# A change to a kernel

A Trainium2 kernel in raw Bass. Each change is traced through the code before it is run; then its result is given, and at the end why.

## The inputs

The reference program's inputs, by name, type and shape:

~~~text
x: float32 [4, 256, 256]
ctx_2048: float32 [4, 64, 256]
itok_BxS_0_1023: int32 [4, 256]
L0_xattn_ln_w: float32 [256]
L0_xattn_ln_b: float32 [256]
L0_xattn_wq: float32 [2048, 256]
L0_xattn_wq_scale: float32 []
L0_xattn_q_in_scale: float32 [256]
L0_xattn_wqx: float32 [2048, 256]
L0_xattn_wqx_scale: float32 []
L0_xattn_qx_in_scale: float32 [256]
L0_xattn_wk: float32 [1024, 256]
L0_xattn_wk_scale: float32 []
L0_xattn_k_in_scale: float32 [256]
L0_xattn_wv: float32 [1024, 256]
L0_xattn_wv_scale: float32 []
L0_xattn_v_in_scale: float32 [256]
L0_xattn_w_kv_x: float32 [2048, 256]
L0_xattn_qln_w: float32 [128]
L0_xattn_qln_b: float32 [128]
L0_xattn_kln_w: float32 [128]
L0_xattn_kln_b: float32 [128]
L0_xattn_qxln_w: float32 [128]
L0_xattn_qxln_b: float32 [128]
L0_xattn_kxln_w: float32 [128]
L0_xattn_kxln_b: float32 [128]
L0_xattn_wproj: float32 [256, 4096]
L0_xattn_proj_w_scale: float32 []
L0_xattn_proj_in_scale: float32 []
L0_xattn_proj_smooth: float32 [4096]
L0_ffn_gate_weight: float32 [32, 256]
L0_ffn_gate_up_proj: float32 [32, 192, 256]
L0_ffn_down_proj: float32 [32, 256, 96]
L0_ffn_similarity: float32 [32, 32]
L1_xattn_W_kvc: float32 [256, 64]
L1_xattn_W_dq: float32 [256, 96]
L1_xattn_W_uq: float32 [96, 2048]
L1_xattn_W_qr: float32 [96, 1024]
L1_xattn_W_uk: float32 [64, 2048]
L1_xattn_W_kr: float32 [64, 64]
L1_xattn_W_uv: float32 [64, 2048]
L1_xattn_W_o: float32 [2048, 256]
L1_ffn_wq_gate: int32 [704, 256]
L1_ffn_s_gate: float32 [704]
L1_ffn_wq_up: int32 [704, 256]
L1_ffn_s_up: float32 [704]
L1_ffn_wq_down: int32 [256, 704]
L1_ffn_s_down: float32 [256]
~~~

## The kernel

This version passes the check below. Parts that the changes do not touch are left out, as marked.

~~~python
from contextlib import ExitStack
import concourse.bass as bass
from concourse import mybir
import numpy as np
ALU = mybir.AluOpType
ACT = mybir.ActivationFunctionType
F32 = mybir.dt.float32
FR = mybir.dt.float32r
BF = mybir.dt.bfloat16
U16 = mybir.dt.uint16
U32 = mybir.dt.uint32
I32 = mybir.dt.int32
# ... lines 13 to 15 left out
STEPS = 16
PARTS = (2, 0, 1)
P2ORDER = (4, 0, 1, 2, 3)
QORDER = [(h, i) for h in range(4) for i in (2, 3, 0, 1)]
SEG = [[(0, 0, 512, 0)], [(1, 512, 512, 0)], [(2, 1024, 256, 0), (3, 1280, 256, 256)]]
# ... lines 21 to 26 stand in the diff
        self.at = {k: by * (i + 1) for i, k in enumerate(keys)}
class Once:
    def __init__(self, e, banks=None):
        self.e, self.banks, self.seen = e, banks, {}
    def wait_ge(self, sem, value):
        if self.seen.get(sem.name, 0) < value:
            self.e.wait_ge(sem, value)
            self.seen[sem.name] = value
    def filled(self, key):
        b, n = self.banks.ended[key]
        self.wait_ge(self.banks.full[b], n)
        return b
# ... lines 39 to 41 left out
class Steps:
    def __init__(self, sem):
        self.sem, self.n = sem, 0
    def up(self):
        self.n += 1
        return self.n
def weave(*gens):
    gens = list(gens)
    while gens:
        for g in list(gens):
            try:
                next(g)
            except StopIteration:
                gens.remove(g)
def chain(*gens):
    for g in gens:
        yield from g()
# ... lines 59 to 79 stand in the diff
        gp = s // 4
        if 0 <= n - 3 < len(units):
            do("values", *units[n - 3])
        if 0 <= n - 2 < len(units):
            do("turn", *units[n - 2])
        if n < len(units):
# ... lines 86 to 98 stand in the diff
        if s % 4 == 0 and 0 < s < STEPS and k == 2:
            do("kt", gp)
        if s % 4 == 0 and 0 < s < STEPS and k == 3:
# ... lines 102 to 175 left out
class Banks:
    def __init__(self, nc, ctx):
        self.full = [ctx.enter_context(nc.semaphore(f"full{b}")) for b in range(8)]
        self.free = [ctx.enter_context(nc.semaphore(f"free{b}")) for b in range(8)]
        self.n, self.m = [0] * 8, [0] * 8
        self.at, self.ended = {}, {}
    def fill(self, key, b, counted=True):
        self.n[b] += 1
        self.m[b] += counted
        self.at[key], self.ended[key] = (b, self.n[b]), (b, self.m[b])
    def ring(self, keys, banks, counted=True):
        for i, key in enumerate(keys):
# ... lines 188 to 192 left out
def program(nc, A, out):
    ctx = ExitStack()
    with ctx:
        def sb(name, shape, dt, c=ctx):
            return c.enter_context(nc.sbuf_tensor(name, shape, dt))
        def sem(name):
            return ctx.enter_context(nc.semaphore(name))
        def count(name, keys, by=1):
            return Count(nc, ctx, name, keys, by)
# ... lines 202 to 206 left out
        mv = sb("mv", [128, 8, 2], F32)
        rs = sb("rs", [128, 8], F32)
        xn = sb("xn", [128, 8, 256], F32)
        wst = [sb(f"wst{i}", [128, 2, 256], F32) for i in range(3)]
        nt = sb("nt", [128, 8], F32)
        xq = [sb(f"xq{i}", [128, 2, 1024], FR) for i in range(4)]
        WH = sb("WH", [128, 2, 1536], FR)
        WL = sb("WL", [128, 2, 1536], FR)
        dst_ = [sb(f"dst{i}", [128, 256], F32) for i in range(2)]
        wdq = sb("l_wdq", [128, 2, 96], F32)
        wkvc = sb("l_wkvc", [128, 2, 64], F32)
        wkr = sb("l_wkr", [64, 2, 128], F32)
        tb_ = sb("l_tb", [128, 512 + 128 + 64], F32)
        KA = sb("l_KA", [128, 256], F32)
        K2 = sb("l_K2", [128, 256], F32)
        kt = sb("l_kt", [128, 2, 256], F32)
        KZ = sb("l_KZ", [128, 4, 2, 64], F32)
        BDK = sb("l_BDK", [128, 4, 128], F32)
        c0 = ExitStack()
        with c0:
            vec = sb("vec", [128, 12], F32, c0)
# ... lines 228 to 236 left out
            nmr = sb("nmr", [128, 8], F32, c0)
            yb = sb("yb0", [128, 2, 512], BF, c0)
            fb = sb("fb0", [128, 2, 512], BF, c0)
            PH = sb("PH", [128, 8, 256], FR, c0)
            PL = sb("PL", [128, 8, 256], FR, c0)
# ... lines 242 to 249 left out
            vx = sb("vx", [128, 4, 256], F32, c0)
# ... lines 251 to 303 left out
        with c2:
            fsc = sb("f_sc", [128, 12 + 256], F32, c2)
            with ExitStack() as cl:
# ... lines 307 to 313 left out
                QA = [sb(f"l_QA{i}", [128, 16, 256], F32, cl) for i in range(2)]
                QB = [sb(f"l_QB{i}", [128, 8, 256], F32, cl) for i in range(2)]
# ... lines 316 to 318 left out
            fsg = [sb(f"f_sg{i}", [128, 512], F32, c2) for i in range(3)]
# ... lines 320 to 325 stand in the diff
            return [flat(W)[:, j % 6 * 512:j % 6 * 512 + 512].rearrange("p (g k m) -> p g k m", g=2, k=2) for W in (WH, WL)]
        def dn_of(j):
            return [flat(xq[z])[:, j % 8 * 256:j % 8 * 256 + 256] for z in (2, 3)]
        B = Banks(nc, ctx)
        two = lambda s, k: [("values", s, k)] if k < 4 else [("values", s, k, 0), ("values", s, k, 1)]
        for key, b in ((("ln", 0), 3), (("ln", 1), 4), (("kx", 0), 5), (("vx", 0), 6), (("ln", 2), 7), (("ln", 3), 7)):
# ... lines 332 to 367 left out
        exped_x = count("exped_x", range(STEPS))
        normed = count("normed", units)
        rounded = count("rounded", [(s, z) for s in range(STEPS) for z in range(2)])
# ... lines 371 to 378 stand in the diff
        scaled_q = count("scaled_q", [(s, h) for s in range(STEPS) for h in NORMED])
        scaled_x = count("scaled_x", range(4))
        w_lo = count("w_lo", [(0, j) for j in (4, 5, 0, 1, 2, 3)] +
                     [(gp, 2 * PARTS[q] + i) for gp in range(1, 4) for q in range(3) for i in range(2)])
        p_hi = count("p_hi", [(gp, p) for gp in range(4) for p in range(4)])
        p_lo = count("p_lo", [(gp, p) for gp in range(4) for p in range(4)])
# ... lines 385 to 407 left out
        ft_hi = count("ft_hi", range(4))
        f_hi = count("f_hi", FFN)
        f_low = count("f_low", FFN)
# ... lines 411 to 441 stand in the diff
        def staged(key):
            if key[:2] == ("w", 0):
                return (P + PT)[key[2]], w_in[key[2]], 16
            n = wst_n[key]
            return wst[n % 3], wst_in[n % 3], 16 * (n // 3 + 1)
        def consumed(key):
            kind = key[0]
# ... lines 449 to 451 left out
            if kind == "vx":
                b, n = B.ended[key]
# ... lines 454 to 461 stand in the diff
            return c.sem, c.at[key[1]]
        def gu_ready(j):
            return consumed(("gu", j))
        def tensor(e):
# ... lines 466 to 474 left out
            def kx(gp):
                src, landed, value = staged(("kx", gp))
                b = fill(("kx", gp))
                w.wait_ge(landed, value)
# ... lines 479 to 484 left out
            def vx_(gp):
                src, landed, value = staged(("vx", gp))
# ... lines 487 to 502 left out
            def p1(gp, c, j):
# ... lines 504 to 521 left out
            def p2(s, j):
# ... lines 523 to 809 left out
                    "values": values2, "project": project2, "f_turn": f_turn, "f_front": f_front, "f_down": f_down}
# ... lines 811 to 830 stand in the diff
                    t = e.activation(xn[:, c, :], xt[:, c, :], ACT.Identity, scale=rs[:, c:c + 1], bias=nmr[:, c:c + 1])
                t.then_inc(centred.sem, 1)
            def div(n):
                h, i = QORDER[n]
                w.wait_ge(prepared, 1)
                if n > 1:
                    w.wait_ge(quantised.sem, quantised.at[QORDER[n - 2]])
                b = w.filled(("ln", h))
                for k in range(2):
                    t = e.activation(yq[:, n % 2, k, :], PS[:, b, k * 256:(k + 1) * 256], ACT.Identity,
                                     scale=sw[:, i, k:k + 1], bias=sb_[:, i, k:k + 1])
                if i == 1:
                    t.then_inc(free[b], 1)
                else:
                    t.then_inc(divided.sem, 1)
            def take_kx(gp):
                b = w.filled(("kx", gp))
                if gp:
                    w.filled(("kt", gp - 1))
                copy(flat(kraw), PS[:, b, :]).then_inc(free[b], 1)
# ... lines 851 to 860 left out
            def take_p1(gp, c, j):
                n_ = 8 * gp + c
                s = n_ // 2
                b = w.filled(("p1", gp, c, j))
                w.wait_ge(vec_in, 64)
                if s > 1:
                    w.filled(("p2", s - 2, P2ORDER[-1]))
                if s > 3 and j == 2:
                    w.filled(("values", s - 4, 3))
                for sc, w0, n, o in SEG[j]:
                    dst = vr[:, n_ % 8, :] if sc == 3 else raw[:, n_ % 4, w0:w0 + n]
                    t = e.activation(dst, PS[:, b, o:o + n], ACT.Copy, scale=sca[:, sc:sc + 1])
                t.then_inc(free[b], 1)
# ... lines 874 to 878 left out
            def take_p2(s, j):
                b = w.filled(("p2", s, j))
                w.wait_ge(prepared, 2)
                if s > 1:
                    w.filled(("scores", s - 2, 3))
                    w.filled(("scores", s - 2, 4))
                dst = (qT, qT, qxT, qxT, kT)[j][s % 2]
                o, v = (0, 2, 0, 2, 0)[j], (0, 0, 4, 4, 2)[j]
                e.activation(dst[:, o:o + 2, :].rearrange("p a b -> p (a b)"), PS[:, b, :], ACT.Identity,
                             scale=ln8[:, v:v + 1], bias=ln8[:, v + 1:v + 2]).then_inc(free[b], 1)
# ... lines 889 to 910 left out
            def take_values(s, k):
                gp = s // 4
                w.wait_ge(prepared, 2)
                if k < 4:
# ... lines 915 to 917 left out
                    e.activation(yT[:, k, :], PS[:, b, 0:256], ACT.Copy,
                                 scale=ismo[:, 8 * gp + k:8 * gp + k + 1]).then_inc(free[b], 1)
                else:
                    for h in range(2):
# ... lines 922 to 924 left out
                        for g in range(2):
                            j = 4 + 2 * g + h
                            t = e.activation(yT[:, j, :], PS[:, b, g * 256:(g + 1) * 256], ACT.Copy,
# ... lines 928 to 938 stand in the diff
                if j < 6:
                    w.filled(("p1", 3, 7, PARTS[-1]))
# ... lines 941 to 944 left out
                copy(flat(WH)[:, o:o + 512], flat(src)).then_inc(gu_hi.sem, 1)
            def split_x(bb):
                b = w.filled(("xs", bb))
                w.filled(("p1", 3, 7, PARTS[-1]))
# ... lines 949 to 954 stand in the diff
                w.wait_ge(zeroed, 1)
                for o in (0, 64):
                    t = copy(BDK[o:o + 64, :, o:o + 64], PS[o:o + 64, b, 0:256].rearrange("p (a c) -> p a c", a=4))
                t.then_inc(free[b], 1)
                b = w.filled("kr")
                copy(flat(kt), PS[:, b, :]).then_inc(free[b], 1)
                w.wait_ge(turned_k, 1)
                k23 = K2[:].rearrange("p (a t) -> p a t", a=4)
# ... lines 963 to 998 stand in the diff
                gp = s // 4
# ... lines 1000 to 1005 left out
                if s == STEPS and k == 1:
                    take_keys()
# ... lines 1008 to 1014 stand in the diff
                    div(14)
# ... lines 1016 to 1025 stand in the diff
                    load_p(0, 2 * k - 6)
                    load_p(0, 2 * k - 5)
                if s % 4 == 2 and gp < 3 and k == 2:
                    take_kx(gp + 1)
                if s % 4 == 0 and 0 < s < STEPS and k == 2:
                    take_kt(gp)
                if s % 4 == 0 and 0 < s < STEPS and k == 3:
                    take_vx(gp)
# ... lines 1034 to 1042 stand in the diff
                    load_gu(k)
                if s == 16 and k == 0:
                    load_gu(5)
            w.emptied(("o", STEPS - 1))
            def early(j, h):
# ... lines 1048 to 1053 left out
                copy(msg[n % 2][:], PS[:, b, :]).then_inc(free[b], 1)
# ... lines 1055 to 1058 left out
            copy(flat(gh), gst[:]).then_inc(gate_hi, 1)
# ... lines 1060 to 1081 left out
            def split_h(n):
                j, h = MOE[n]
                src = msg[n % 3][:] if j >= NPRE else pre[2 * j + h]
# ... lines 1085 to 1169 left out
        def vector(e):
# ... lines 1171 to 1183 left out
            def ln_steps(bb, n, signal):
                cs, b2 = range(2 * bb, 2 * bb + 2 * n), slice(2 * bb, 2 * bb + 2 * n)
# ... lines 1186 to 1240 left out
            def ln_rest():
                cs = range(2, 8)
                w.wait_ge(x_in[1], 16)
                for c in cs:
                    e.bn_stats(st[:, c, :], xt[:, c, :]).then_inc(dv.sem, 1)
                    t = dv.up()
                    yield
                w.wait_ge(dv.sem, t)
                for c in cs:
                    e.bn_aggr(mv[:, c, :], st[:, c, :]).then_inc(dv.sem, 1)
# ... lines 1251 to 1264 stand in the diff
                w.wait_ge(dv.sem, t)
                e.tensor_scalar(y.bitcast(I32), v.bitcast(I32), 1, None, ALU.logical_shift_right).then_inc(dv.sem, 1)
# ... lines 1267 to 1276 stand in the diff
                    e.tensor_tensor(m, y, y, ALU.mult).then_inc(dv.sem, 1)
                    t = dv.up()
# ... lines 1279 to 1284 left out
                    e.tensor_scalar(m, m, -0.5, 1.5, ALU.mult, ALU.add).then_inc(dv.sem, 1)
# ... lines 1286 to 1292 left out
            def quantise(n):
                h, i = QORDER[n]
                if i == 1:
                    w.emptied(("ln", h))
                else:
                    w.wait_ge(divided.sem, divided.at[h, i])
                if n:
                    w.wait_ge(quantised.sem, quantised.at[QORDER[n - 1]])
                two = lambda v: v[:, 0, :].rearrange("p (a b) -> p a b", a=2)
                yield from quant(yq[:, n % 2, :, :], two(fb), two(yb), xq[i][:, :, h * 256:(h + 1) * 256], quantised.sem)
            counted = {}
            def stats(gp, c, j):
                n = 8 * gp + c
                s = n // 2
                o = s % 2 * 20 + c % 2 * 10
                w.emptied(("p1", gp, c, j))
                if s > 1:
                    w.wait_ge(roots.sem, roots.at[s - 2])
                for h in HEADS[j]:
                    e.bn_stats(st6[:, o + h, :], raw[:, n % 4, h * 128:(h + 1) * 128]).then_inc(dv.sem, 1)
                    counted[s] = dv.up()
                    yield
            def begin_q(s):
# ... lines 1316 to 1349 left out
            def stats_x(gp):
                w.emptied(("kx", gp))
                for i in range(4):
                    e.bn_stats(st6[:, 40 + i, :], kraw[:, i // 2, (i % 2) * 128:(i % 2 + 1) * 128]).then_inc(dv.sem, 1)
                    t = dv.up()
                    yield
                w.wait_ge(dv.sem, t)
                if gp:
                    w.wait_ge(scaled_x.sem, scaled_x.at[gp - 1])
                for i in range(4):
                    e.bn_aggr(mvk[:, i, :], st6[:, 40 + i, :]).then_inc(dv.sem, 1)
                    t = dv.up()
                    yield
                w.wait_ge(dv.sem, t)
                yield from rsqrt_begin(mvk[:, :, 1], rsk[:, :], roots_x.sem)
# ... lines 1365 to 1381 left out
            def norm(s, k):
# ... lines 1383 to 1389 left out
                else:
                    p3 = flat(P_).rearrange("p (j t) -> p j t", t=64)
                    w.wait_ge(exped_x.sem, exped_x.at[s])
                    e.tensor_reduce(m[:, 1, :], p3, X, ALU.add).then_inc(dv.sem, 1)
# ... lines 1394 to 1398 left out
            def round_y(s, z):
# ... lines 1400 to 1403 left out
                else:
# ... lines 1405 to 1414 stand in the diff
                w.wait_ge(projected.sem, projected.at[s, 3])
# ... lines 1416 to 1418 left out
                e.scalar_tensor_tensor(xv, PS[:, b, :], sproj[:, 0:1], xv, ALU.mult, ALU.add).then_inc(free[b], 1)
            def split_x(bb):
# ... lines 1421 to 1423 left out
                e.tensor_tensor(xq[1][:, :, cols], PS[:, b, :].rearrange("p (k t) -> p k t", k=2),
                                xq[0][:, :, cols].bitcast(F32), ALU.subtract).then_inc(free[b], 1)
            def ln_m(bb):
                w.emptied(("o", 12 + bb))
                weave(ln_steps(bb, 1, xn_m.sem))
            ln_first()
            w.wait_ge(vec_in, 64)
            e.reciprocal(ivec[:].rearrange("p a b -> p (a b)"), vec[:, 4:12]).then_inc(dv.sem, 1)
            w.wait_ge(dv.sem, dv.up())
            e.tensor_tensor(sw[:], ivec[:], vec[:, 0:2].unsqueeze(1).to_broadcast([128, 4, 2]), ALU.mult)
            e.tensor_tensor(sb_[:], ivec[:], vec[:, 2:4].unsqueeze(1).to_broadcast([128, 4, 2]), ALU.mult).then_inc(prepared, 1)
            e.reciprocal(ismo[:, :], smo[:, :])
            e.tensor_tensor(sproj[:], sca[:, 4:5], sca[:, 5:6], ALU.mult)
# ... lines 1437 to 1450 stand in the diff
            for n in range(len(units) + 5):
                s, k = n // 5, n % 5
# ... lines 1453 to 1455 left out
                if n < len(units):
                    maxima(s, k)
# ... lines 1458 to 1474 stand in the diff
                    load_p(0, 1)
# ... lines 1476 to 1478 left out
                if s % 4 == 2 and gp < 3 and k == 4:
                    one.append(lambda: stats_x(gp + 1))
# ... lines 1481 to 1487 stand in the diff
                    add_o(s - 2)
# ... lines 1489 to 1498 left out
            dv = Steps(sem("vector_experts"))
# ... lines 1500 to 1503 left out
            e.tensor_tensor(flat(gl), gst[:], flat(gh).bitcast(F32), ALU.subtract).then_inc(gate_lo, 1)
# ... lines 1505 to 1655 left out
            def turn_q(bb, part):
# ... lines 1657 to 1659 left out
                for p in (range(4 * part, 4 * part + 4) if part < 2 else range(4)):
                    dst, tab = (QA[i], 0) if part < 2 else (QB[i], 256)
# ... lines 1662 to 1682 left out
            def scale(c):
# ... lines 1684 to 1736 left out
            def finish(bb):
# ... lines 1738 to 1742 left out
                e.tensor_tensor(xv, xv, nv, ALU.add).then_inc(done.sem, 1)
# ... lines 1744 to 1755 left out
        def gpsimd(e):
# ... lines 1757 to 1775 stand in the diff
                for _ in range(3):
                    e.tensor_tensor(n, y, y, ALU.mult).then_inc(po.sem, 1)
                    w.wait_ge(po.sem, po.up())
                    e.tensor_tensor(n, n, v, ALU.mult).then_inc(po.sem, 1)
                    w.wait_ge(po.sem, po.up())
                    e.tensor_scalar(n, n, -0.5, 1.5, ALU.mult, ALU.add).then_inc(po.sem, 1)
                    w.wait_ge(po.sem, po.up())
                    e.tensor_tensor(y, y, n, ALU.mult).then_inc(po.sem, 1)
                    w.wait_ge(po.sem, po.up())
            def norm_x(gp):
                w.wait_ge(roots_x.sem, roots_x.at[gp])
                newton(mvk[:, :, 1], rsk[:, :], ntq[:, 0:4])
                e.tensor_scalar(mvk[:, :, 0], mvk[:, :, 0], -1.0, 1.0, ALU.mult, ALU.mult).then_inc(po.sem, 1)
                w.wait_ge(po.sem, po.up())
# ... lines 1790 to 1805 left out
            def load_gu(j):
                src, landed, value = staged(("gu", j))
                o = slice(j % 6 * 512, j % 6 * 512 + 512)
                w.wait_ge(gu_hi.sem, gu_hi.at[j])
                e.tensor_tensor(flat(WL)[:, o], flat(src), flat(WH)[:, o].bitcast(F32), ALU.subtract).then_inc(gu_lo_p.sem, 1)
            def load_dn(j):
                hi, lo = dn_of(j)
                src = dst_[j % 2][:]
# ... lines 1814 to 1818 left out
                e.tensor_scalar(hi, src, 1.0, 1.0, ALU.mult, ALU.mult).then_inc(po.sem, 1)
                w.wait_ge(po.sem, po.up())
# ... lines 1821 to 1836 stand in the diff
                        for z in range(2):
                            v = kt[:, z, :].rearrange("p (a t) -> p a t", a=4)
                            t = e.tensor_tensor(v, v, tb_[:, 512 + 64 * z:576 + 64 * z].unsqueeze(1).to_broadcast([128, 4, 64]),
                                                ALU.mult)
# ... lines 1841 to 1851 stand in the diff
                        load_gu(k)
                        load_dn(k)
# ... lines 1854 to 1868 left out
            for j in range(9):
                src, landed, value = staged(("f", j))
# ... lines 1871 to 1878 left out
                w.wait_ge(po.sem, po.up())
                e.tensor_scalar(hi, wf, 1.0, 1.0, ALU.mult, ALU.mult).then_inc(po.sem, 1)
                w.wait_ge(po.sem, po.up())
                e.tensor_tensor(lo, wf, hi.bitcast(F32), ALU.subtract).then_inc(f_lo.sem, 1)
        def sync(e):
# ... lines 1884 to 1886 left out
            def stage(key):
                dst, landed, _ = staged(key)
                n = wst_n[key] if key in wst_n else 0
                if n > 2:
                    w.wait_ge(*consumed(wst_keys[n - 3]))
                kind = key[0]
                if kind == "kx":
                    o, a = dst[:], A["wkvx"][key[1], :, :, 0:256]
                elif kind == "vx":
# ... lines 1896 to 1903 stand in the diff
                    j = key[1]
# ... lines 1905 to 1910 stand in the diff
                e.dma_start(dst_[j % 2][:], A["wdn"][j]).then_inc(dst_in[j % 2], 16)
            stage(("w", 0, 4))
            stage(("w", 0, 5))
            e.dma_start(xt[:, 2:8, :], xin[:, 2:8, :]).then_inc(x_in[1], 16)
            stage(("w", 0, 0))
            stage(("w", 0, 1))
# ... lines 1917 to 1929 stand in the diff
            for o, n in ((gst, "gate"), (cst, "cst"), (idb, "idb"), (sel, "sel")):
                e.dma_start(o[:], A[n]).then_inc(router_in, 16)
            w.wait_ge(sim_zero, 1)
            for j in range(4):
                e.dma_start(bd[32 * j:32 * j + 32, 32 * j:32 * j + 32], A["sim"]).then_inc(sim_in, 16)
            for o, n in ((wuq[:], "wuq"), (wuk[:], "wuk"), (aw[:, :, 64:128], "wqr"), (wrt[:], "wrt")):
                e.dma_start(o, A[n]).then_inc(q_in, 16)
# ... lines 1937 to 1945 left out
            e.dma_start(fsc[:], A["fsc"]).then_inc(fsc_in, 16)
# ... lines 1947 to 1970 left out
def layout(v):
# ... lines 1972 to 1978 left out
    two = lambda a: a.reshape(2, 128).T
# ... lines 1980 to 2013 left out
    o["wkr"] = f(np.stack([np.tile(kr, (1, 2)), np.tile(krr, (1, 2))], axis=1))
# ... lines 2015 to 2023 left out
    F = "L1_ffn_"
# ... lines 2025 to 2028 left out
    gu = np.stack([wide(g[F + "wq_gate"]), wide(g[F + "wq_up"])]).reshape(2, 6, 128, 2, 128)
# ... lines 2030 to 2040 left out
    A = {n: nc.dram_tensor(f"in_{n}", a.shape, mybir.dt.from_np(a.dtype), kind="ExternalInput").ap()
         for n, a in arrays.items()}
# ... lines 2043 to 2046 left out
~~~

## The check

Each version is built for the chip and then run in the instruction-level simulator with its race detector on. The run must end, and the outputs must be finite and agree with the reference within bounds. A version can fail by a data race, a semaphore race, a deadlock, NaN or inf, wrong values, a read of memory that it has not written, or a refusal by the build. The simulator fills memory that was never written with NaN and refuses most reads of bytes that still belong to an earlier tile.

## Change 1, to the kernel above

~~~diff
--- before.py
+++ after.py
@@ -21,6 +21,7 @@
 HEADS = (range(0, 4), range(4, 8), range(8, 10))
 NORMED = (8, 9, 0, 1, 2, 3, 4, 5, 6, 7)
 NPRE = 7
+WORDER = ((4, 5), (0,), (1,), (2, 3))
 class Count:
     def __init__(self, nc, ctx, name, keys, by=1):
         self.sem = ctx.enter_context(nc.semaphore(name))
@@ -59,21 +60,21 @@
 def attention_order(do):
     do("ln", 0)
     do("kx", 0)
-    for c in range(2):
-        do("p1", 0, c, PARTS[0])
+    for q in range(3):
+        for c in range(2):
+            do("p1", 0, c, PARTS[q])
     do("ln", 1)
-    for c in range(2):
-        do("p1", 0, c, PARTS[1])
     do("vx", 0)
-    for c in range(2):
-        do("p1", 0, c, PARTS[2])
     do("ln", 2)
-    for q in range(3):
+    for q in range(2):
         for c in range(2, 4):
             do("p1", 0, c, PARTS[q])
+    do("p2", 0, P2ORDER[0])
+    do("p2", 0, P2ORDER[1])
+    for c in range(2, 4):
+        do("p1", 0, c, PARTS[2])
     do("kt", 0)
-    for j in P2ORDER:
-        do("p2", 0, j)
+    do("p2", 0, P2ORDER[2])
     units = [(s, k) for s in range(STEPS) for k in range(5)]
     for n in range(len(units) + 5):
         s, k = n // 5, n % 5
@@ -86,13 +87,14 @@
             do("scores", s, k)
         if 0 < s < STEPS and k == 0:
             do("p2", s, P2ORDER[4])
-        q = k - 1 if s == 0 else k
-        if s + 2 < STEPS and 0 <= q < 3:
+        if s == 0 and k < 2:
+            do("p2", 0, P2ORDER[3 + k])
+        if s + 2 < STEPS and k < 3:
             for c in (2 * ((s + 2) % 4), 2 * ((s + 2) % 4) + 1):
-                do("p1", (s + 2) // 4, c, PARTS[q])
+                do("p1", (s + 2) // 4, c, PARTS[k])
         if s + 1 < STEPS and k:
             do("p2", s + 1, P2ORDER[k - 1])
-        if (s, k) == (0, 2):
+        if (s, k) == (0, 1):
             do("ln", 3)
         if s % 4 == 2 and gp < 3 and k == 2:
             do("kx", gp + 1)
@@ -320,6 +322,7 @@
             fhh = [sb(f"f_hh{i}", [128, 512], FR, c2) for i in range(3)]
             fhl = [sb(f"f_hl{i}", [128, 512], FR, c2) for i in range(3)]
         flat = lambda t: t[:].rearrange("p a b -> p (a b)")
+        pst = [KZ[:].rearrange("p a b c -> p (a b c)"), flat(BDK), flat(kt), tb_[:, 0:512]]
         fh, fl = (flat(W).rearrange("p (j n) -> p j n", j=6) for W in (WH, WL))
         fdh, fdl = (flat(xq[z])[:, 0:1536].rearrange("p (j n) -> p j n", j=6) for z in (2, 3))
         def gu_of(j):
@@ -371,8 +374,8 @@
         centred = count("centred", range(4))
         prepared = sem("prepared")
         divided = count("divided", [u for u in QORDER if u[1] != 1])
-        w_hi = count("w_hi", (4, 5, 0, 1, 2, 3))
-        rooted = sem("rooted")
+        w_hi = count("w_hi", [(gp, 2 * PARTS[q] + i) for gp in range(4) for q in range(3) for i in range(2)])
+        guessed, rooted = sem("guessed"), sem("rooted")
         quantised = count("quantised", QORDER)
         roots = count("roots", range(STEPS))
         roots_x = count("roots_x", range(4))
@@ -411,31 +414,16 @@
         downed_f = count("downed_f", FFN)
         done = count("done", range(4))
         wst_keys = [("kx", 0), ("vx", 0)]
-        for s in range(STEPS + 1):
-            for k in range(5):
-                q = k - 1 if s == 0 else k
-                if s % 4 == 1 and 1 < s < STEPS and k == 2:
-                    wst_keys += [("p", s // 4, 2), ("p", s // 4, 3)]
-                if s % 4 == 1 and s < 12 and q < 3:
-                    wst_keys += [("w", s // 4 + 1, 2 * PARTS[q]), ("w", s // 4 + 1, 2 * PARTS[q] + 1)]
-                if s == 0 and k > 2:
-                    wst_keys += [("p", 0, 2 * k - 6), ("p", 0, 2 * k - 5)]
-                if s % 4 == 2 and s < 12 and k == 2:
-                    wst_keys.append(("kx", s // 4 + 1))
-                if s % 4 == 0 and 0 < s < STEPS and k == 3:
-                    wst_keys.append(("vx", s // 4))
-                if s % 4 == 0 and 0 < s < STEPS and k == 3:
-                    wst_keys += [("p", s // 4, 0), ("p", s // 4, 1)]
-                if s == 15:
-                    wst_keys.append(("gu", k))
-                if s == 16 and k == 0:
-                    wst_keys.append(("gu", 5))
+        for gp in range(1, 4):
+            wst_keys += [("w", gp, j) for j in sum(WORDER, ())] + [("kx", gp), ("vx", gp)]
+        wst_keys += [("gu", j) for j in range(6)]
         wst_keys += [("gu", j) for j in range(6, 24)] + [("f", j) for j in range(9)]
         wst_n = {key: n for n, key in enumerate(wst_keys)}
         wst_in = [sem(f"wst_in{i}") for i in range(3)]
         dst_in = [sem(f"dst_in{i}") for i in range(2)]
         x_in = [sem(f"x_in{h}") for h in range(2)]
         w_in = [sem(f"w_in{j}") for j in range(6)]
+        p_in = [sem(f"p_in{p}") for p in range(4)]
         id_in, ctx_in, vec_in = sem("id_in"), sem("ctx_in"), sem("vec_in")
         tb_in, q_in, router_in, sim_in = sem("tb_in"), sem("q_in"), sem("router_in"), sem("sim_in")
         wo_in, fsc_in, seg_in, stored = sem("wo_in"), sem("fsc_in"), sem("seg_in"), sem("stored")
@@ -454,8 +442,6 @@
                 return full[b], n
             if kind == "w":
                 return w_lo.sem, w_lo.at[key[1:]]
-            if kind == "p":
-                return p_lo.sem, p_lo.at[key[1:]]
             if kind == "f":
                 return f_lo.sem, f_lo.at[key[1]]
             c = gu_lo_p if key[1] < 13 else gu_lo_d
@@ -811,20 +797,31 @@
             late_order(lambda kind, *a: late[kind](*a))
         def scalar(e):
             w = Once(e, B)
+            ac = Steps(sem("scalar_steps"))
             def copy(dst, src):
                 return e.activation(dst, src, ACT.Copy)
             for o, n in ((vec, "vec"), (sca, "sca"), (ln8, "ln8"), (smo, "smo")):
                 e.dma_start(o[:], A[n]).then_inc(vec_in, 16)
             e.dma_start(idf[:], A["idf"]).then_inc(id_in, 16)
             e.dma_start(ctxT[:], A["ctxT"].rearrange("(k p) t -> p k t", p=128)).then_inc(ctx_in, 16)
-            def load_w(j):
-                src, landed, value = staged(("w", 0, j))
-                s = (0, 0, 1, 1, 2, 3)[j]
+            def load_w(gp, j):
+                src, landed, value = staged(("w", gp, j))
+                s, o = (0, 0, 1, 1, 2, 3)[j], slice(j * 256, (j + 1) * 256)
+                scale = [vec[:, 4 + 2 * s + k:5 + 2 * s + k] for k in range(2)]
                 w.wait_ge(landed, value)
                 w.wait_ge(vec_in, 64)
-                for k in range(2):
-                    t = e.activation(WH[:, k, j * 256:(j + 1) * 256], src[:, k, :], ACT.Copy, scale=vec[:, 4 + 2 * s + k:5 + 2 * s + k])
-                t.then_inc(w_hi.sem, 1)
+                if gp:
+                    w.filled(("p1", gp - 1, 7, j // 2))
+                if j < 4:
+                    for k in range(2):
+                        t = e.activation(WH[:, k, o], src[:, k, :], ACT.Copy, scale=scale[k])
+                    t.then_inc(w_hi.sem, 1)
+                else:
+                    for k in range(2):
+                        t = e.activation(src[:, k, :], src[:, k, :], ACT.Copy, scale=scale[k])
+                    t.then_inc(ac.sem, 1)
+                    w.wait_ge(ac.sem, ac.up())
+                    copy(WH[:, :, o], src[:]).then_inc(w_hi.sem, 1)
             def centre(h):
                 w.wait_ge(rooted, 1)
                 for c in (2 * h, 2 * h + 1):
@@ -928,11 +925,11 @@
                                              scale=ismo[:, 8 * gp + j:8 * gp + j + 1])
                         t.then_inc(free[b], 1)
             def load_p(gp, p):
-                src, landed, value = staged(("p", gp, p))
-                w.wait_ge(landed, value)
+                two = slice(2 * p, 2 * p + 2)
+                w.wait_ge(p_in[p], 16 * (gp + 1))
                 if gp:
                     w.wait_ge(projected.sem, projected.at[4 * gp - 1, p])
-                copy(PH[:, 2 * p:2 * p + 2, :], src[:]).then_inc(p_hi.sem, 1)
+                copy(PH[:, two, :].rearrange("p a b -> p (a b)"), pst[p]).then_inc(p_hi.sem, 1)
             def load_gu(j):
                 src, landed, value = staged(("gu", j))
                 w.wait_ge(landed, value)
@@ -949,6 +946,7 @@
                 copy(xq[0][:, :, bb * 256:(bb + 1) * 256],
                      PS[:, b, :].rearrange("p (k t) -> p k t", k=2)).then_inc(xs_hi.sem, 1)
             def take_keys():
+                w.wait_ge(p_lo.sem, p_lo.at[3, 2])
                 b = w.filled("kc")
                 copy(KA[0:64, :], PS[0:64, b, 0:256]).then_inc(free[b], 1)
                 b = w.filled("bk")
@@ -963,36 +961,42 @@
                 for o in (0, 64):
                     copy(KZ[o:o + 64, :, o // 64, :], k23[o:o + 64]).then_inc(keys_in, 1)
                 copy(KA[64:128, :], K2[64:128, :]).then_inc(keys_in, 1)
-            load_w(4)
-            load_w(5)
+            load_w(0, 4)
+            load_w(0, 5)
             div(0)
             div(1)
-            for j in range(4):
-                load_w(j)
-            for h in range(1, 4):
-                centre(h)
+            load_w(0, 0)
+            load_w(0, 1)
+            take_kx(0)
             div(2)
+            load_w(0, 2)
+            load_w(0, 3)
             div(3)
-            take_kx(0)
             for c in range(2):
                 take_p1(0, c, PARTS[0])
+            centre(1)
+            for q in range(1, 3):
+                for c in range(2):
+                    take_p1(0, c, PARTS[q])
+            centre(2)
+            centre(3)
             div(4)
-            for c in range(2):
-                take_p1(0, c, PARTS[1])
             div(5)
             take_vx(0)
-            for c in range(2):
+            div(6)
+            for c in range(2, 4):
+                take_p1(0, c, PARTS[0])
+            div(7)
+            for c in range(2, 4):
+                take_p1(0, c, PARTS[1])
+            take_p2(0, P2ORDER[0])
+            take_p2(0, P2ORDER[1])
+            for c in range(2, 4):
                 take_p1(0, c, PARTS[2])
-            div(6)
-            div(7)
-            for q in range(3):
-                for c in range(2, 4):
-                    take_p1(0, c, PARTS[q])
             div(8)
             div(9)
             take_kt(0)
-            for j in P2ORDER:
-                take_p2(0, j)
+            take_p2(0, P2ORDER[2])
             units = [(s, k) for s in range(STEPS) for k in range(5)]
             for n in range(len(units) + 5):
                 s, k = n // 5, n % 5
@@ -1008,7 +1012,7 @@
                 if (s, k) == (0, 0):
                     div(10)
                     div(11)
-                if (s, k) == (0, 3):
+                if (s, k) == (0, 2):
                     div(12)
                     div(13)
                 if (s, k) == (1, 0):
@@ -1016,10 +1020,11 @@
                     div(15)
                 if 0 < s < STEPS and k == 0:
                     take_p2(s, P2ORDER[4])
-                q = k - 1 if s == 0 else k
-                if s + 2 < STEPS and 0 <= q < 3:
+                if s == 0 and k < 2:
+                    take_p2(0, P2ORDER[3 + k])
+                if s + 2 < STEPS and k < 3:
                     for c in (2 * ((s + 2) % 4), 2 * ((s + 2) % 4) + 1):
-                        take_p1((s + 2) // 4, c, PARTS[q])
+                        take_p1((s + 2) // 4, c, PARTS[k])
                 if s + 1 < STEPS and k:
                     take_p2(s + 1, P2ORDER[k - 1])
                 if s == 0 and k > 2:
@@ -1034,9 +1039,12 @@
                 if s % 4 == 1 and 1 < s < STEPS and k == 2:
                     load_p(gp, 2)
                     load_p(gp, 3)
-                if s % 4 == 0 and 0 < s < STEPS and k == 3:
+                if s % 4 == 0 and 0 < s < STEPS and k == 4:
                     load_p(gp, 0)
                     load_p(gp, 1)
+                if s % 4 == 1 and s < 12 and k < 4:
+                    for j in WORDER[k]:
+                        load_w(gp + 1, j)
                 if s > 13 and k == 4:
                     split_x(s - 14)
                 if s == 15:
@@ -1251,14 +1259,14 @@
                     t = dv.up()
                     yield
                 w.wait_ge(dv.sem, t)
-                yield from ln_root(slice(2, 8))
-                t = dv.n
-                yield
-                w.wait_ge(dv.sem, t)
-                e.scalar_tensor_tensor(nmr[:, 2:8], mv[:, 2:8, 0], -1.0, rs[:, 2:8], ALU.mult, ALU.mult).then_inc(rooted, 1)
-                yield
+                e.tensor_scalar(mv[:, 2:8, 0], mv[:, 2:8, 0], -1.0, None, ALU.mult)
+                yield from ln_guess(slice(2, 8), guessed)
             def ln_root(b2):
                 v, y, m = mv[:, b2, 1], rs[:, b2], nt[:, b2]
+                yield from ln_guess(b2, dv.sem)
+                yield from newton(v, y, m, dv.up())
+            def ln_guess(b2, signal):
+                v, y = mv[:, b2, 1], rs[:, b2]
                 e.tensor_scalar(v, v, 1.0 + EPS, EPS * EPS, ALU.mult, ALU.add).then_inc(dv.sem, 1)
                 t = dv.up()
                 yield
@@ -1267,10 +1275,8 @@
                 t = dv.up()
                 yield
                 w.wait_ge(dv.sem, t)
-                e.tensor_scalar(y.bitcast(I32), y.bitcast(I32), -1.0, float(0x5F3759DF), ALU.mult, ALU.add).then_inc(dv.sem, 1)
-                t = dv.up()
+                e.tensor_scalar(y.bitcast(I32), y.bitcast(I32), -1.0, float(0x5F3759DF), ALU.mult, ALU.add).then_inc(signal, 1)
                 yield
-                yield from newton(v, y, m, t)
             def newton(v, y, m, t):
                 for _ in range(3):
                     w.wait_ge(dv.sem, t)
@@ -1405,10 +1411,9 @@
                     w.wait_ge(quantised.sem, quantised.at[QORDER[-1]])
                 yield from quant(four(yT), flat(fb), flat(yb), four(cat), rounded.sem)
             def load_p(gp, p):
-                src, landed, value = staged(("p", gp, p))
                 w.wait_ge(p_hi.sem, p_hi.at[gp, p])
                 two = slice(2 * p, 2 * p + 2)
-                e.tensor_tensor(PL[:, two, :], src[:], PH[:, two, :].bitcast(F32), ALU.subtract).then_inc(p_lo.sem, 1)
+                e.tensor_tensor(PL[:, two, :], pst[p].rearrange("p (a b) -> p a b", a=2), PH[:, two, :].bitcast(F32), ALU.subtract).then_inc(p_lo.sem, 1)
             def add_o(s):
                 bb = s % 4
                 xv = xt[:, 2 * bb:2 * bb + 2, :].rearrange("p a b -> p (a b)")
@@ -1437,14 +1442,15 @@
             for j in (0, 4):
                 t = e.tensor_scalar(ln8[:, j:j + 2], ln8[:, j:j + 2], float(128 ** -0.5), None, ALU.mult)
             t.then_inc(prepared, 1)
-            weave(chain(lambda: quantise(0), lambda: quantise(1)), ln_rest())
-            weave(quantise(2), chain(lambda: stats_x(0)))
-            weave(quantise(3), chain(*[lambda c=c: stats(0, c, 2) for c in range(2)]))
-            weave(chain(*[lambda c=c, j=j: stats(0, c, j) for j in (0, 1) for c in (0, 1)], lambda: begin_q(0)),
-                  chain(lambda: quantise(4), lambda: quantise(5)))
-            weave(quantise(6))
-            weave(quantise(7), chain(*[lambda c=c: stats(0, c, 2) for c in (2, 3)]))
-            weave(chain(*[lambda c=c, j=j: stats(0, c, j) for j in (0, 1) for c in (2, 3)], lambda: begin_q(1)),
+            weave(ln_rest())
+            for n in range(4):
+                weave(quantise(n))
+            weave(stats_x(0))
+            weave(chain(*[lambda c=c, q=q: stats(0, c, PARTS[q]) for q in range(3) for c in (0, 1)], lambda: begin_q(0)))
+            for n in range(4, 7):
+                weave(quantise(n))
+            weave(quantise(7), chain(*[lambda c=c: stats(0, c, PARTS[0]) for c in (2, 3)]))
+            weave(chain(*[lambda c=c, q=q: stats(0, c, PARTS[q]) for q in (1, 2) for c in (2, 3)], lambda: begin_q(1)),
                   chain(lambda: quantise(8), lambda: quantise(9)))
             dv = Steps(sem("vector_attention"))
             units = [(s, k) for s in range(STEPS) for k in range(5)]
@@ -1458,17 +1464,15 @@
                 one, other = [], []
                 if s == 0 and k < 2:
                     other.append(lambda: quantise(10 + k))
-                if (s, k) == (0, 4):
-                    other.append(lambda: quantise(12))
-                    other.append(lambda: quantise(13))
+                if s == 0 and k > 2:
+                    other.append(lambda: quantise(9 + k))
                 if s == 1 and k < 2:
                     other.append(lambda: quantise(14 + k))
                 if s + 2 < STEPS:
-                    q = k - 1 if s == 0 else k
-                    if 0 < q < 4:
+                    if 0 < k < 4:
                         for c in (2 * ((s + 2) % 4), 2 * ((s + 2) % 4) + 1):
-                            one.append(lambda c=c: stats((s + 2) // 4, c, PARTS[q - 1]))
-                    if q == 3:
+                            one.append(lambda c=c: stats((s + 2) // 4, c, PARTS[k - 1]))
+                    if k == 3:
                         one.append(lambda: begin_q(s + 2))
                 if (s, k) == (0, 4):
                     load_p(0, 0)
@@ -1481,7 +1485,7 @@
                 if s % 4 == 1 and 1 < s < STEPS and k == 3:
                     load_p(gp, 2)
                     load_p(gp, 3)
-                if s % 4 == 0 and 0 < s < STEPS and k == 4:
+                if s % 4 == 1 and 1 < s < STEPS and k == 1:
                     load_p(gp, 0)
                     load_p(gp, 1)
                 if s > 1 and k == 2:
@@ -1757,19 +1761,13 @@
             w = Once(e, B)
             po = Steps(sem("gpsimd_steps"))
             def load_w(gp, j):
-                src, landed, value = staged(("w", gp, j))
+                src = staged(("w", gp, j))[0]
                 s, o = (0, 0, 1, 1, 2, 3)[j], slice(j * 256, (j + 1) * 256)
-                w.wait_ge(landed, value)
-                w.wait_ge(vec_in, 64)
-                if gp == 0:
-                    w.wait_ge(w_hi.sem, w_hi.at[j])
-                for k in range(2):
-                    t = e.tensor_scalar(src[:, k, :], src[:, k, :], vec[:, 4 + 2 * s + k:5 + 2 * s + k], 1.0, ALU.mult, ALU.mult)
-                t.then_inc(po.sem, 1)
-                w.wait_ge(po.sem, po.up())
-                if gp:
-                    w.filled(("p1", gp - 1, 7, j // 2))
-                    e.tensor_scalar(WH[:, :, o], src[:], 1.0, 1.0, ALU.mult, ALU.mult).then_inc(po.sem, 1)
+                w.wait_ge(w_hi.sem, w_hi.at[gp, j])
+                if j < 4:
+                    for k in range(2):
+                        t = e.tensor_scalar(src[:, k, :], src[:, k, :], vec[:, 4 + 2 * s + k:5 + 2 * s + k], 1.0, ALU.mult, ALU.mult)
+                    t.then_inc(po.sem, 1)
                     w.wait_ge(po.sem, po.up())
                 e.tensor_tensor(WL[:, :, o], src[:], WH[:, :, o].bitcast(F32), ALU.subtract).then_inc(w_lo.sem, 1)
             def newton(v, y, n):
@@ -1821,16 +1819,19 @@
                 e.tensor_tensor(lo, src, hi.bitcast(F32), ALU.subtract).then_inc(dn_lo.sem, 1)
             for j in (4, 5, 0, 1, 2, 3):
                 load_w(0, j)
+            w.wait_ge(guessed, 1)
+            newton(mv[:, 2:8, 1], rs[:, 2:8], nt[:, 2:8])
+            e.tensor_tensor(nmr[:, 2:8], mv[:, 2:8, 0], rs[:, 2:8], ALU.mult).then_inc(rooted, 1)
             norm_x(0)
             norm_q(0)
             norm_q(1)
             for s in range(STEPS + 1):
                 gp = s // 4
-                if s == 12:
+                if s == 14:
+                    w.wait_ge(p_lo.sem, p_lo.at[3, 1])
                     e.memset(KZ[:], 0.0)
                     e.memset(BDK[:], 0.0).then_inc(zeroed, 1)
                 for k in range(5):
-                    q = k - 1 if s == 0 else k
                     if s == STEPS and k == 1:
                         w.wait_ge(tb_in, 64)
                         w.emptied("kr")
@@ -1841,11 +1842,14 @@
                         t.then_inc(po.sem, 1)
                         w.wait_ge(po.sem, po.up())
                         e.tensor_tensor(K2[:], kt[:, 0, :], kt[:, 1, :], ALU.add).then_inc(turned_k, 1)
-                    if s % 4 == 1 and s < 12 and q < 3:
-                        load_w(gp + 1, 2 * PARTS[q])
-                        load_w(gp + 1, 2 * PARTS[q] + 1)
-                    if s + 2 < STEPS and q == 3:
+                    if s % 4 == 1 and s < 12 and k < 3:
+                        for j in WORDER[k]:
+                            load_w(gp + 1, j)
+                    if s + 2 < STEPS and k == 3:
                         norm_q(s + 2)
+                    if s % 4 == 1 and s < 12 and k == 3:
+                        for j in WORDER[k]:
+                            load_w(gp + 1, j)
                     if s % 4 == 2 and gp < 3 and k == 4:
                         norm_x(gp + 1)
                     if s == 15:
@@ -1896,8 +1900,6 @@
                     o, a = dst[:], A["wkvx"][key[1], :, :, 256:512]
                 elif kind == "w":
                     o, a = dst[:], A["wall"][key[1], :, :, key[2] * 256:(key[2] + 1) * 256]
-                elif kind == "p":
-                    o, a = dst[:], A["wproj"][key[1], :, 2 * key[2]:2 * key[2] + 2, :]
                 elif kind == "gu":
                     o, a = dst[:], A["wgu"][key[1]].rearrange("p g k m -> p g (k m)")
                 else:
@@ -1905,6 +1907,10 @@
                     o = flat(dst).bitcast(I32)
                     a = A["fgu"][j] if j < 6 else A["fdn"][:, (j - 6) * 512:(j - 5) * 512]
                 e.dma_start(o, a).then_inc(landed, 16)
+            def stage_p(gp, p):
+                if gp:
+                    w.wait_ge(p_lo.sem, p_lo.at[gp - 1, p])
+                e.dma_start(pst[p], A["wproj"][gp, :, 2 * p:2 * p + 2, :].rearrange("p a b -> p (a b)")).then_inc(p_in[p], 16)
             def stage_dn(j):
                 if j > 1:
                     w.wait_ge(dn_lo.sem, dn_lo.at[j - 2])
@@ -1917,13 +1923,33 @@
             stage(("kx", 0))
             stage(("w", 0, 2))
             stage(("w", 0, 3))
-            for key in wst_keys[1:wst_n["gu", 6]]:
-                if key == ("p", 3, 0):
-                    for o, n in ((wdq, "wdq"), (wkvc, "wkvc"), (wkr, "wkr"), (tb_, "rope")):
-                        e.dma_start(o[:], A[n]).then_inc(tb_in, 16)
-                stage(key)
-                if key[0] == "gu":
-                    stage_dn(key[1])
+            stage(("vx", 0))
+            for p in range(4):
+                stage_p(0, p)
+            for gp in range(4):
+                if gp:
+                    stage(("vx", gp))
+                if gp < 3:
+                    stage(("w", gp + 1, 4))
+                    stage(("w", gp + 1, 5))
+                if gp:
+                    stage_p(gp, 0)
+                    stage_p(gp, 1)
+                if gp < 3:
+                    stage(("w", gp + 1, 0))
+                if gp:
+                    stage_p(gp, 2)
+                    stage_p(gp, 3)
+                if gp < 3:
+                    for j in range(1, 4):
+                        stage(("w", gp + 1, j))
+                    stage(("kx", gp + 1))
+            w.wait_ge(p_lo.sem, p_lo.at[3, 3])
+            for o, n in ((wdq, "wdq"), (wkvc, "wkvc"), (wkr, "wkr"), (tb_, "rope")):
+                e.dma_start(o[:], A[n]).then_inc(tb_in, 16)
+            for j in range(6):
+                stage(("gu", j))
+                stage_dn(j)
             stage_dn(6)
             stage_dn(7)
             w.emptied(("o", STEPS - 1))
~~~

### Trace

1. Hunks in order.
 - `WORDER` is new.
 - `attention_order` reorders the prologue, splits `p2(0,·)`, and moves `p1` for s=2 and `("ln",3)` one unit earlier.
 - `pst` aliases KZ, BDK, kt and `tb_[:,0:512]`.
 - `w_hi` grows to (gp,j); `guessed` is new.
 - `wst_keys` loses the "p" keys; `p_in[4]` is new.
 - Scalar: `load_w(gp,j)`, `load_p` from `pst`, a wait in `take_keys`, new prologue and loop positions.
 - Vector: `ln_guess` split out, `load_p`, new quantise/stats order.
 - GpSimd: `load_w`, Newton for chunks 2..7, memset moved to s=14.
 - Sync: `stage_p` and an explicit staging order.

2. Staging sizes. KZ is 4·2·64=512 floats per partition, BDK 4·128=512, kt 2·256=512, and the `tb_` slice is 512. The source `wproj[gp,:,2p:2p+2,:]` gives 512. All are F32 and no tensor is added, so space is unchanged.

3. Are `pst` bytes reused safely? `stage_p(gp,p)` waits `p_lo.at[gp-1,p]`. Scalar reads after `p_in[p] >= 16*(gp+1)`, and vector reads after `p_hi`. Each p has its own semaphore and at most one DMA in flight, so counts 16,32,48,64 are unambiguous. At the end, KZ and BDK are cleared after `p_lo.at[3,1]`, kt is written in `take_keys` after `p_lo.at[3,2]`, and `rope` is loaded after `p_lo.at[3,3]`. Vector issues `load_p` in order 0,1 (s=13,k=1) then 2,3 (k=3), matching the `p_lo` keys. This closes for the printed users.

4. The `wst` ring. Keys: kx0=0, vx0=1, w(1,4..3)=2..7, kx1=8, vx1=9, w(2,·)=10..15, ..., vx3=25, gu0=26. Sync issues kx0, vx0, then for gp=0 w(1,4),(1,5),(1,0),(1,1..3),kx1, then vx1, and so on: the same order.
 Middle trip: w(2,0) is n=12 and waits for vx1, used at s=4,k=3; it is needed at s=5,k=1. `stage_p(1,0)` precedes that wait, so scalar `load_p(1,0)` at s=4,k=4 is served. w(2,1), n=13, waits `w_lo(2,4)` from s=5,k=0 and is needed at k=2. kx2, n=16, waits `w_lo(2,1)` from s=5,k=2. gu0 waits `w_lo(3,3)`, long done when `p_lo.at[3,3]` arrives at s=13. No cycle.

5. `load_w`. For j<4 scalar writes WH from src scaled, then `w_hi`; GpSimd scales src in place, waits `po`, and forms WL. For j≥4 scalar scales src, waits `ac`, copies to WH, and GpSimd only subtracts. Both give scaled−hi. For gp>0, `w.filled(("p1", gp - 1, 7, j // 2))` protects WH directly and WL through `w_hi`. At s=1: k=0 fills part 2 (j=4,5), k=1 part 0 (j=0), k=2 covers j=1, also part 0, and part 1 is filled, k=3 takes j=2,3. Scalar's `take_p1` precedes `load_w`. `w_hi` and `w_lo` orders are both 4,5,0,1,2,3. GpSimd's dropped `vec_in` and DMA waits are covered by scalar's waits before `w_hi`. Closed.

6. The root. Is the negation `e.tensor_scalar(mv[:, 2:8, 0], ...)` without an increment ordered before GpSimd reads it? Its operands were waited for by `w.wait_ge(dv.sem, t)`; three later vector instructions follow on the queue, the last raising `guessed`. The Trainium skill's VectorE page has a held next op start only after the pipe empties but warns that the drain does not make a read-after-write safe. Here the two later instructions wait on `dv.sem` values raised after the negation on the strict FIFO queue, and the reader waits for `guessed`. GpSimd then runs three Newton rounds with `po` waits, and `nmr = (-mean)*rs` raises `rooted`. `nt[:,2:8]` is used by GpSimd only at this point.

7. Does `dv.up()` after the yield of `ln_guess` miscount? With another generator woven in, the number could be that of another instruction. `ln_rest` now uses `guessed` with no final `up`, and `ln_m` weaves `ln_steps` alone. The body of `ln_first` is left out; a lone generator counts exactly. No failure is shown.

8. Prologue order. Tensor: ln0, kx0, six p1, ln1, vx0, ln2, p1 of c=2,3 parts 2 and 0, p2(0,4), p2(0,0), part 1, kt0, p2(0,1). Scalar evacuates p1, p2 and kt in the same sequence. Segment scales link part 2 to i=2,3, part 0 to i=0, part 1 to i=1: blocks 0 and 1 need quantise 0..3 and 4..7. div(2) needs quantise 0; div(3) needs 1; div(6) needs 4; div(7) needs 5. Vector runs 0..3, then stats, then 4..6, then 7 beside the stats of c=2,3, whose first `emptied` is met by scalar before div(7). GpSimd `norm_q(0)` needs `begin_q(0)`, placed before quantise(4). Closed.

9. The loop at s=0. ln3 at (0,1) needs bank 7 from div(11), issued at (0,0), which needs quantise 9 from the prologue. div(12),(13) at (0,2) need 10 and 11, run by vector at (0,0),(0,1). p1 for c=4,5 uses 8,9, then 10, then 11. Quantise 12,13 run at k=3,4 and 14,15 at s=1. The order closes.

10. A tight place: scalar's `take_p1(0,4,2)` at (0,0) has s=2 and waits `w.filled(("p2", s - 2, P2ORDER[-1]))`, which is p2(0,3). Tensor issues that at (0,1), after p1 of c=4,5 and scores(0,1). Can scalar's stall block it? The wait keeps `raw` slot 0 from being overwritten before p2(0,3) has read it. Scalar has already taken p2(0,2) and run div(10),(11). The printed ln, kx and vx fills use banks 3..7. With three remaining banks shared by p1 and p2 alone, the entry three back from p2(0,3) is p2(0,2), already emptied; with a separate p2 ring, the predecessor is also p2(0,2). A shared ring of two banks would lock. The ring lines are left out, so nothing printed produces the cycle.

11. The p loads. Scalar `load_p(gp,0)` moved to (4gp,4), and vector's to (4gp+1,1). values(4gp,3) is issued at (4gp+1,1) by the n−3 rule, so its rounding and projection follow; the vector load does not come after a tensor wait that holds back scores(4gp+1,1). The project positions are left out.

12. Weighing. No race, uninitialised read or illegal operand was found. The residual risks are the hidden bank order and the wait of step 10. The riskiest new access is the DMA into KZ, BDK, kt and `tb_`, closed by `w.wait_ge(p_lo.sem, p_lo.at[gp - 1, p])` and the three final `p_lo` waits. The forecast is a pass.

Verdict before the run: it passes the check (chance of passing: 74 in 100).

### Result

The version passed the check. It also gave the right result on a Trainium2 chip.

## Why change 1 passed

A near version deadlocked:

~~~text
DeadlockException: Deadlock detected!
simulate(): machine quiescent with 30 timeline(s) still parked — deadlock:
  core 0 I-104: parked on SemWait { wait: SyncWait { sync_type: semaphore, id: 134, ant_name: Some("p_lo"), wait_mode: sem_ge_imm, wait_value: Some(7), wait_reg: None }, receive_overhead_ns: 0 }
  core 0 I-11393: parked on SemWait { wait: SyncWait { sync_type: semaphore, id: 124, ant_name: Some("w_hi"), wait_mode: sem_ge_imm, wait_value: Some(18), wait_reg: None }, receive_overhead_ns: 35 }
[cut]
~~~

From that version to this one (the hunks that bear on the fault; 8 others are left out):

~~~diff
--- before.py
+++ after.py
@@ -322,4 +323,5 @@
             fhl = [sb(f"f_hl{i}", [128, 512], FR, c2) for i in range(3)]
         flat = lambda t: t[:].rearrange("p a b -> p (a b)")
+        pst = [KZ[:].rearrange("p a b c -> p (a b c)"), flat(BDK), flat(kt), tb_[:, 0:512]]
         fh, fl = (flat(W).rearrange("p (j n) -> p j n", j=6) for W in (WH, WL))
         fdh, fdl = (flat(xq[z])[:, 0:1536].rearrange("p (j n) -> p j n", j=6) for z in (2, 3))
@@ -413,22 +415,7 @@
         done = count("done", range(4))
         wst_keys = [("kx", 0), ("vx", 0)]
-        for s in range(STEPS + 1):
-            for k in range(5):
-                if s % 4 == 1 and 1 < s < STEPS and k == 2:
-                    wst_keys += [("p", s // 4, 2), ("p", s // 4, 3)]
-                if s % 4 == 1 and s < 12 and k < 3:
-                    wst_keys += [("w", s // 4 + 1, 2 * PARTS[k]), ("w", s // 4 + 1, 2 * PARTS[k] + 1)]
-                if s == 0 and k > 2:
-                    wst_keys += [("p", 0, 2 * k - 6), ("p", 0, 2 * k - 5)]
-                if s % 4 == 2 and s < 12 and k == 2:
-                    wst_keys.append(("kx", s // 4 + 1))
-                if s % 4 == 0 and 0 < s < STEPS and k == 3:
-                    wst_keys.append(("vx", s // 4))
-                if s % 4 == 0 and 0 < s < STEPS and k == 3:
-                    wst_keys += [("p", s // 4, 0), ("p", s // 4, 1)]
-                if s == 15:
-                    wst_keys.append(("gu", k))
-                if s == 16 and k == 0:
-                    wst_keys.append(("gu", 5))
+        for gp in range(1, 4):
+            wst_keys += [("w", gp, j) for j in sum(WORDER, ())] + [("kx", gp), ("vx", gp)]
+        wst_keys += [("gu", j) for j in range(6)]
         wst_keys += [("gu", j) for j in range(6, 24)] + [("f", j) for j in range(9)]
         wst_n = {key: n for n, key in enumerate(wst_keys)}
@@ -455,6 +443,4 @@
             if kind == "w":
                 return w_lo.sem, w_lo.at[key[1:]]
-            if kind == "p":
-                return p_lo.sem, p_lo.at[key[1:]]
             if kind == "f":
                 return f_lo.sem, f_lo.at[key[1]]
@@ -940,9 +926,9 @@
                         t.then_inc(free[b], 1)
             def load_p(gp, p):
-                src, landed, value = staged(("p", gp, p))
-                w.wait_ge(landed, value)
+                two = slice(2 * p, 2 * p + 2)
+                w.wait_ge(p_in[p], 16 * (gp + 1))
                 if gp:
                     w.wait_ge(projected.sem, projected.at[4 * gp - 1, p])
-                copy(PH[:, 2 * p:2 * p + 2, :], src[:]).then_inc(p_hi.sem, 1)
+                copy(PH[:, two, :].rearrange("p a b -> p (a b)"), pst[p]).then_inc(p_hi.sem, 1)
             def load_gu(j):
                 src, landed, value = staged(("gu", j))
@@ -1041,7 +1028,4 @@
                 if s + 1 < STEPS and k:
                     take_p2(s + 1, P2ORDER[k - 1])
-                if s % 4 == 1 and s < 12 and k < 3:
-                    load_w(gp + 1, 2 * PARTS[k])
-                    load_w(gp + 1, 2 * PARTS[k] + 1)
                 if s == 0 and k > 2:
                     load_p(0, 2 * k - 6)
@@ -1056,7 +1040,10 @@
                     load_p(gp, 2)
                     load_p(gp, 3)
-                if s % 4 == 0 and 0 < s < STEPS and k == 3:
+                if s % 4 == 0 and 0 < s < STEPS and k == 4:
                     load_p(gp, 0)
                     load_p(gp, 1)
+                if s % 4 == 1 and s < 12 and k < 4:
+                    for j in WORDER[k]:
+                        load_w(gp + 1, j)
                 if s > 13 and k == 4:
                     split_x(s - 14)
@@ -1920,4 +1908,8 @@
                     a = A["fgu"][j] if j < 6 else A["fdn"][:, (j - 6) * 512:(j - 5) * 512]
                 e.dma_start(o, a).then_inc(landed, 16)
+            def stage_p(gp, p):
+                if gp:
+                    w.wait_ge(p_lo.sem, p_lo.at[gp - 1, p])
+                e.dma_start(pst[p], A["wproj"][gp, :, 2 * p:2 * p + 2, :].rearrange("p a b -> p (a b)")).then_inc(p_in[p], 16)
             def stage_dn(j):
                 if j > 1:
@@ -1932,11 +1924,31 @@
             stage(("w", 0, 2))
             stage(("w", 0, 3))
-            for key in wst_keys[1:wst_n["gu", 6]]:
-                if key == ("p", 3, 0):
-                    for o, n in ((wdq, "wdq"), (wkvc, "wkvc"), (wkr, "wkr"), (tb_, "rope")):
-                        e.dma_start(o[:], A[n]).then_inc(tb_in, 16)
-                stage(key)
-                if key[0] == "gu":
-                    stage_dn(key[1])
+            stage(("vx", 0))
+            for p in range(4):
+                stage_p(0, p)
+            for gp in range(4):
+                if gp:
+                    stage(("vx", gp))
+                if gp < 3:
+                    stage(("w", gp + 1, 4))
+                    stage(("w", gp + 1, 5))
+                if gp:
+                    stage_p(gp, 0)
+                    stage_p(gp, 1)
+                if gp < 3:
+                    stage(("w", gp + 1, 0))
+                if gp:
+                    stage_p(gp, 2)
+                    stage_p(gp, 3)
+                if gp < 3:
+                    for j in range(1, 4):
+                        stage(("w", gp + 1, j))
+                    stage(("kx", gp + 1))
+            w.wait_ge(p_lo.sem, p_lo.at[3, 3])
+            for o, n in ((wdq, "wdq"), (wkvc, "wkvc"), (wkr, "wkr"), (tb_, "rope")):
+                e.dma_start(o[:], A[n]).then_inc(tb_in, 16)
+            for j in range(6):
+                stage(("gu", j))
+                stage_dn(j)
             stage_dn(6)
             stage_dn(7)
~~~

It could most easily have broken where scalar waits for staged weights while sync waits for scalar.

In the near version p and w blocks shared `wst`. By its `wst_keys`, the keys near s=5 run p(1,2), p(1,3), w(2,2), w(2,3). Staging w(2,3) therefore waits on the key three back, `p_lo` of (1,2), count 4+2+1 = 7. That needs `p_hi` from scalar `load_p(1, 2)`, but the removed `load_w` block stood above it in the k=2 body, so scalar was stuck in `load_w(2, 3)` awaiting that DMA. GpSimd waits on `w_hi` of (2,3), count 18. The message prints exactly 7 and 18; it names no engines, so sync for I-104 and GpSimd for I-11393 are likely. s=1 escapes because of `1 < s`.

Here `pst` takes p out of the ring and `wst_keys` holds only w, kx, vx, gu and f. w(2,3) is key 15 and waits on key 12, w(2,0), loaded at k=1. The only wait in `stage_p` itself is `p_lo.at[gp - 1, p]`, and scalar runs `load_p(gp, 2)` at k=2 above its `load_w`. The deciding rule, from the code: a slot's refill must not need work that its own consumer's engine issues after waiting for that refill. The message prints two of the parked waits; the cycle that joins them is read from the code.

The trace in hindsight. The forecast was right. Step 4 decided it: its ring numbers recount correctly (w(2,0) 12, w(2,1) 13, kx2 16, vx3 25, gu0 26), and no p key remains between them. It stopped short of w(2,2) and w(2,3), the place where the near version locked; keys 14 and 15 wait on w(2,5) and w(2,0), so its conclusion stands. Step 12 named the aliased DMA as riskiest, which is a real hazard but not the one shown by the near version.

Steps 7, 10 and 11 rested partly on left-out lines: the bodies of `ln_first` and `ln_steps`, the bank rings and the project positions. The pass settles step 10's doubt about a lock for the simulator, and the reported chip run gave the right result.

To carry over. When two streams share a staging ring, work out for each refill which key it waits on, and check that the consuming engine issues that key's work before it waits for the refill. Do this again when blocks in the consumer's loop body change order.
